# A change to a kernel

A Trainium2 kernel in raw Bass. Each change is traced through the code before it is run; then its result is given, and at the end why.

## The inputs

From the reference program:

~~~python
kernel_name = 'mk_adj_resnorm_d2_adj_512_050c91'
_drawn_inputs = setup_inputs
def setup_inputs(seed: int = 0):
    np.random.seed(seed)
    _w = jnp.asarray
    def _rec_inputs():
        import jax
        import jax.numpy as jnp
        _gk = jax.random.key(seed)
        x = -0.0002928 + 1 * jax.random.normal(jax.random.fold_in(_gk, 1), (3327, 512), jnp.float32)
        _a = jax.random.bernoulli(jax.random.fold_in(_gk, 2), 0.00961827, (3327, 3327))
        _af = _a.astype(jnp.float32)
        adj = _af
        return x, adj
    x, adj = _rec_inputs()
    def _L0_gnn_setup():
        import jax, jax.numpy as jnp
        import numpy as np
        N = 8192
        D = 512
        L = 2
        NEG_SLOPE = 0.01
        def _gat_layer(x, W, adj):
            proj = x @ W
            Wh, Ws = jnp.split(proj, 2, axis=-1)
            scores = Wh @ Ws.T
            a = jax.nn.softmax(scores, axis=-1) * adj
            out = a @ Wh
            out = out + x
            return jax.nn.leaky_relu(out, NEG_SLOPE)
        key = jax.random.key(seed)
        k1, k2, k3 = jax.random.split(key, 3)
        inputs = jax.random.normal(k1, (N, D), dtype=jnp.float32)
        adj = jax.random.randint(k2, (N, N), 0, 2).astype(jnp.float32)
        W_stack = jax.random.normal(k3, (L, D, 2 * D), dtype=jnp.float32) * (1.0 / np.sqrt(D))
        return {'inputs': inputs, 'adj': adj, 'W_stack': W_stack}
    _L0_gnn_all = _L0_gnn_setup()
    _L0_gnn_in = {k: v for k, v in _L0_gnn_all.items() if k in ('W_stack', )}
    del _L0_gnn_all
    def _L1_gnn_setup():
        import jax, jax.numpy as jnp
        import numpy as np
        def _bin_sign(v):
            return jnp.sign(v)
        def _bin_sign_z(v):
            return jnp.maximum(jnp.sign(v), 0.0)
        key = jax.random.key(seed)
        k1, k2, k3 = jax.random.split(key, 3)
        N, D_IN, D_OUT = (8192, 512, 512)
        x = jax.random.normal(k1, (N, D_IN), dtype=jnp.float32)
        support = jax.random.uniform(k2, (N, N), dtype=jnp.float32)
        weight = jax.random.normal(k3, (D_OUT, D_IN), dtype=jnp.float32)
        return {'x': x, 'support': support, 'weight': weight}
    _L1_gnn_all = _L1_gnn_setup()
    _L1_gnn_in = {k: v for k, v in _L1_gnn_all.items() if k in ('weight', )}
    del _L1_gnn_all
    return {
        "x": x,
        "adj": adj,
        "L0_gnn_W_stack": _L0_gnn_in["W_stack"],
        "L1_gnn_weight": _L1_gnn_in["weight"],
    }
def setup_inputs(seed=0):
    import zlib
    import numpy as np
    out = dict(_drawn_inputs(seed))
    spreads = {}
    factors = {}
    for name, (base, spread) in spreads.items():
        noise = np.random.default_rng([zlib.crc32(name.encode()), seed]).standard_normal(out[name].shape)
        drawn = base * np.exp(spread * noise) if base else spread * noise
        out[name] = jnp.asarray(drawn.astype(out[name].dtype))
    for name, factor in factors.items():
        out[name] = (out[name] * factor).astype(out[name].dtype)
    return out
~~~

## The kernel

This version passes the check below. Parts that the changes do not touch are left out, as marked.

~~~python
import math
from contextlib import ExitStack
import concourse.bass as bass
from concourse import mybir
from concourse.alu_op_type import AluOpType as ALU
ACT = mybir.ActivationFunctionType
F32 = mybir.dt.float32
F32R = mybir.dt.float32r
F16 = mybir.dt.float16
BF16 = mybir.dt.bfloat16
U16 = mybir.dt.uint16
U32 = mybir.dt.uint32
AX_X = mybir.AxisListType.X
REDUCE_MAX = bass.bass_isa.ReduceOp.max
P = 128
# ... lines 16 to 44 left out
        yield t, t % 4
def fixed(t):
    return isinstance(t, int)
def from_tile(t, first):
    return not fixed(t) or t >= first
def before_end(t, ahead, tiles):
    return not fixed(t) or t + ahead < tiles
def landed(t, b, transfers=1, ring=2):
    return (t - b) * (16 * transfers // ring) + 16 * transfers
class Chain:
    def __init__(self, engine, sem, per_tile=0):
        self.engine, self.sem, self.per_tile = engine, sem, per_tile
        self.base, self.done = 0, 0
    def tile(self, t):
        self.base, self.done = t * self.per_tile, 0
    def link(self, instruction):
        self.done += 1
        instruction.then_inc(self.sem, 1)
        self.engine.wait_ge(self.sem, self.base + self.done)
def build(nc, N, x, adj, adj_t, w_stack, weight, out):
    NP, D = x.shape
    T = NP // P
    DC = D // P
    J = T // 2
    LAYERS = w_stack.shape[0]
    assert T == 4 * WIDE + 2 and D == BANK
    with ExitStack() as whole:
        def sem(name):
            return whole.enter_context(nc.semaphore(name))
        def keep(name, shape, dt):
            return whole.enter_context(nc.sbuf_tensor(name, shape, dt))
        kept = {
            "scales": keep("scales", [P, 8], F32),
            "norms2": keep("norms2", [P, T], F32),
            "row_scale": keep("row_scale", [P, T], F32),
            "evict": keep("evict", [P, T], F32),
            "var_eps": keep("var_eps", [P, T], F32),
            "adj_low": keep("adj_low", [P, 2 * J * STEPS], F32),
        }
        sems = {name: sem(name) for name in (
            "w_loaded", "w_peak", "w_peak_all", "w_scale_ready", "w_hi", "w_split", "squared", "norm_peak", "norm_all",
            "norm_filled", "roots_ready", "row_scale_ready", "evict_ready", "x_hi", "x_lo", "rows_made", "rows_copied",
            "keys_summed", "queries_summed", "keys_hi", "keys_lo", "values_hi", "values_lo", "sums_hi", "sums_lo",
            "sums_stored", "products_made", "scores_copied", "scores_read", "shift_ready", "drop_ready", "drop_done",
            "exp_done", "masked", "probs_hi", "probs_split", "mixed", "accumulated", "x_used", "rows_done",
            "adj_checked", "pad_zeroed", "weight_loaded", "negative_made", "signs_made", "signs_turned",
            "above", "bits_turned", "sign_products", "products_kept", "products_stored")}
        sems.update({name: [sem(f"{name}{r}") for r in range(count)] for name, count in (
            ("x_loaded", 4), ("x_turned", 4), ("keys_turned", 2), ("adj_loaded", 3), ("row_loaded", 2), ("first_loaded", 2), ("stored", 2),
            ("project_chain", LAYERS), ("attend_chain", LAYERS), ("adj_cast", LAYERS))})
        sems["q_ready"] = [[sem(f"q_ready{b}{n}") for n in range(3)] for b in (0, 1)]
        sems["probs_ready"] = [[sem(f"probs_ready{b}{u}") for u in (0, 1)] for b in range(LAG)]
        x_mid = nc.dram_tensor("x_mid", [NP, D], F32, kind="Internal").ap()
        centred = nc.dram_tensor("centred", [NP, D], F32, kind="Internal").ap()
        adj_t16 = nc.dram_tensor("adj_t16", list(adj_t.shape), BF16, kind="Internal").ap()
        products_kept = nc.dram_tensor("products_kept", [NP, D], F16, kind="Internal").ap()
        s_rows = nc.dram_tensor("s_rows", [J * P, 4 * D], F16, kind="Internal").ap()
        layer_in = x
        with ExitStack() as s:
            values = s.enter_context(nc.sbuf_tensor("values", [P, T, 2, D], F16))
            keys_t = s.enter_context(nc.sbuf_tensor("keys_t", [P, 2, 7, 2, 2 * WIDE * P], F16))
            keys_last = s.enter_context(nc.sbuf_tensor("keys_last", [P, 2, DC, 2 * P], F16))
            for layer in range(LAYERS):
                last = layer == LAYERS - 1
                layer_out = centred if last else x_mid
                project(nc, sems, layer, layer_in, w_stack, kept, values, keys_t, keys_last, s_rows, T, DC, D)
                attend(nc, sems, layer, layer_in, x, adj, layer_out, kept, values, keys_t, keys_last, s_rows,
                       weight, products_kept, adj_t, adj_t16, N, NP, T, DC, D, last)
                layer_in = x_mid
        binary_layer(nc, sem, centred, products_kept, adj_t, adj_t16, out, kept, T, DC, D)
SCALE, KEY_SCALE_INV2, NEG_INV2, OUT_SCALE, W_SCALE = 0, 1, 2, 3, 4
B12, B11, B21, B22, T1, T2, T3, T4 = range(8)
A11, A12, A21, A22, S1, S2, S3, S4 = range(8)
def project(nc, sems, layer, x_in, w_stack, kept, values, keys_t, keys_last, s_rows, T, DC, D):
    scales, norms2, row_scale, evict = (kept[n] for n in ("scales", "norms2", "row_scale", "evict"))
    (w_loaded, w_peak, w_peak_all, w_scale_ready, w_hi, w_split, squared, norm_peak, norm_all, norm_filled, roots_ready,
     row_scale_ready, evict_ready) = (
        sems[n] for n in ("w_loaded", "w_peak", "w_peak_all", "w_scale_ready", "w_hi", "w_split", "squared",
                          "norm_peak", "norm_all", "norm_filled", "roots_ready", "row_scale_ready", "evict_ready"))
    x_loaded, x_turned = sems["x_loaded"], sems["x_turned"]
    x_hi, x_lo, rows_made, rows_copied, keys_summed, queries_summed = (
        sems[n] for n in ("x_hi", "x_lo", "rows_made", "rows_copied", "keys_summed", "queries_summed"))
    keys_hi, keys_lo, values_hi, values_lo, sums_hi, sums_lo = (
        sems[n] for n in ("keys_hi", "keys_lo", "values_hi", "values_lo", "sums_hi", "sums_lo"))
    keys_turned, sums_stored = sems["keys_turned"], sems["sums_stored"]
    own = sems["project_chain"][layer]
    W2 = w_stack.shape[2]
    H = D // 2
    J = T // 2
    RING, X_RING = 4, 3
    first_pair, first_tile = layer * J, layer * T
    def landed_turn(t):
        g = first_tile + t
        return 16 * (g // RING + 1)
    def turn_sem(t):
        return x_turned[(first_tile + t) % RING]
    def load_sem(i):
        return x_loaded[(first_pair + i) % RING]
    def landed_load(i):
        return 16 * ((first_pair + i) // RING + 1)
    with ExitStack() as s:
# ... lines 146 to 165 left out
        with nc.Block() as block:
            @block.sync
            def _(sp):
# ... lines 169 to 179 left out
                def turn_keys(i):
                    if i < J - 1:
                        for half, done in ((HI, keys_hi), (LO, keys_lo)):
                            sp.wait_ge(done, first_pair + i + 1)
                            sp.dma_start_transpose(
                                keys_t[:, half, :, :, i * P:(i + 1) * P].rearrange("p b c n -> p (b c) n"),
                                key_rows[:, half]).then_inc(keys_turned[half], 16)
                    else:
                        for half, done in ((HI, keys_hi), (LO, keys_lo)):
                            sp.wait_ge(done, first_pair + i + 1)
                            for two in (0, 1):
                                sp.dma_start_transpose(
                                    keys_last[:, half, :, two * P:(two + 1) * P],
                                    key_rows[:, half, two * D:(two + 1) * D]).then_inc(keys_turned[half], 16)
# ... lines 194 to 199 left out
                for i in range(J if layer == 0 else RING):
                    load_x(i)
                for i in range(J):
# ... lines 203 to 208 left out
                    if layer > 0 and i + RING < J:
                        load_x(i + RING)
                for i in range(J - 3, J):
                    turn_keys(i)
                    store_sums(i)
                for half in (HI, LO):
                    sp.wait_ge(keys_turned[half], 16 * (J + 1) * (layer + 1))
                sp.wait_ge(sums_stored, 16 * J * (layer + 1))
            @block.gpsimd
            def _(pool):
# ... lines 219 to 245 left out
                for i in range(J):
                    if i < J - 1:
# ... lines 248 to 250 left out
            def _(act):
# ... lines 252 to 260 left out
                def copy_rows(t, side):
# ... lines 262 to 264 left out
                    if side == 0:
# ... lines 266 to 268 left out
                        if i == J - 1 and two == 1:
# ... lines 270 to 281 left out
                def halve_keys(i):
                    act.wait_ge(rows_copied, 4 * (first_pair + i) + 3)
                    used = 4 if i == J - 1 else 7
                    if i < J - 1:
                        act.wait_ge(keys_summed, 4 * (first_pair + i + 1 - layer))
                    if i >= 1:
                        act.wait_ge(keys_turned[HI], 16 * (layer * (J + 1) + i))
# ... lines 289 to 318 left out
                for i in range(J):
# ... lines 320 to 327 left out
                halve_keys(J - 1)
                halve_sums(J - 1)
            @block.vector
            def _(dve):
# ... lines 332 to 341 left out
                def halve_keys(i):
                    used = 4 if i == J - 1 else 7
                    dve.wait_ge(keys_hi, first_pair + i + 1)
                    if i >= 1:
                        dve.wait_ge(keys_turned[LO], 16 * (layer * (J + 1) + i))
# ... lines 347 to 397 left out
                for i in range(J):
# ... lines 399 to 404 left out
                halve_keys(J - 1)
                halve_sums(J - 1)
# ... lines 407 to 426 left out
STEPS = 7
# ... lines 428 to 431 left out
def attend(nc, sems, layer, x_in, x_first, adj, rows_out, kept, values, keys_t, keys_last, s_rows,
           weight, products_out, adj_t, adj_t16, N, NP, T, DC, D, last_layer):
# ... lines 434 to 439 left out
    q_ready, adj_loaded, probs_ready = sems["q_ready"], sems["adj_loaded"], sems["probs_ready"]
    row_loaded, first_loaded, stored, own = (
        sems["row_loaded"], sems["first_loaded"], sems["stored"], sems["attend_chain"][layer])
    if last_layer:
        weight_loaded, negative_made, signs_made, signs_turned = (
            sems[n] for n in ("weight_loaded", "negative_made", "signs_made", "signs_turned"))
        above, bits_turned, sign_products, products_kept, products_stored = (
            sems[n] for n in ("above", "bits_turned", "sign_products", "products_kept", "products_stored"))
    adj_cast = sems["adj_cast"][layer]
    J = T // 2
    H = D // 2
    COLS = 2 * 2 * P
    first_pair = layer * J
    first_window = first_pair * STEPS
    windows = J * STEPS
# ... lines 455 to 460 left out
    def wide(w):
        return step_of(w) < WIDE
    def key_tiles(w):
        return 4 if wide(w) else 2
# ... lines 465 to 476 left out
    def late_tiles(w, *after):
        for u, steps in enumerate(after):
            i = (w - steps) // STEPS - 1
            if 0 <= i < J and (w - steps) % STEPS == 0:
                yield 2 * i + u, u
# ... lines 482 to 493 left out
    uses = 4 if last_layer else 2
    def used(i, n):
        return layer * 2 * J + uses * i + n
    with ExitStack() as s:
# ... lines 498 to 518 left out
        if last_layer:
# ... lines 520 to 524 left out
            product_rows = work[:].rearrange("p u d -> p (u d)").bitcast(F16).rearrange("p (u d) -> p u d", u=2)[:, :, 0:D]
# ... lines 526 to 538 left out
        def queries(i, block, half, c):
            places = {A11: 4 * half, A12: 4 * half + 2, A21: 8 + 4 * half, A22: 8 + 4 * half + 2}
            at = places[block] if block in places else 16 + 8 * half + 2 * (block - S1)
            return q_t[:, (first_pair + i) % 2, at + c, :]
        with nc.Block() as block:
            @block.sync
            def _(sp):
                def turn_queries(i):
                    if i >= 2:
                        sp.wait_ge(products_made, products_before(STEPS * (i - 1)))
                    if last_layer and i == 1:
                        sp.wait_ge(signs_made, 1)
                    b = (first_pair + i) % 2
                    for n, (rows, into) in enumerate((
                            (values[:, 2 * i].rearrange("p h d -> p (h d)"), q_t[:, b, 0:8]),
                            (s_rows[i * P:(i + 1) * P, :], q_t[:, b, 16:32]),
                            (values[:, 2 * i + 1].rearrange("p h d -> p (h d)"), q_t[:, b, 8:16]))):
                        sp.dma_start_transpose(into, rows).then_inc(q_ready[b][n], 16)
                def load_adj(w, u):
                    n = unit(w, u)
                    if (w, u) >= (1, 1):
                        sp.wait_ge(masked, n - ADJ_RING + 1)
                        if not last_layer:
                            sp.wait_ge(adj_checked, n - ADJ_RING + 1)
                    t = 2 * pair_of(w) + u
                    at = step_of(w) * COLS
                    sp.dma_start(adj_rows[:, n % ADJ_RING, 0:width(w)],
                                 adj[t * P:(t + 1) * P, at:at + width(w)]).then_inc(adj_loaded[n % ADJ_RING], 16)
                def turn_probs(w, u):
                    sp.wait_ge(probs_split, through(w, u))
                    if w >= LAG:
                        sp.wait_ge(mixed, through(w - LAG, u))
                    sp.dma_start_transpose(probs_t[:, turned_slot(w), u, 0:2 * key_tiles(w)],
                                           halves[:, unit(w, u) % HALF_RING, 0:2 * width(w)]).then_inc(probs_sem(w, u), 16)
                def load_x(i):
                    if i >= 1:
                        sp.wait_ge(x_used, used(i, 0))
                    for u in (0, 1):
                        t = 2 * i + u
                        sp.dma_start(x_rows[:, u], x_in[t * P:(t + 1) * P, :]).then_inc(row_loaded[u], 16)
                def load_first(i, u):
                    t = 2 * i + u
                    sp.wait_ge(x_used, used(i, u + 1))
                    sp.dma_start(x_rows[:, u], x_first[t * P:(t + 1) * P, :]).then_inc(first_loaded[u], 16)
                def store(t):
                    sp.wait_ge(rows_done, layer * T + t + 1)
                    sp.dma_start(rows_out[t * P:(t + 1) * P, :], work[:, t % 2]).then_inc(stored[t % 2], 16)
                def turn_bits(t):
                    sp.wait_ge(above, t + 1)
                    if t >= 1:
                        sp.wait_ge(sign_products, t)
                    sp.dma_start_transpose(bits_t[:], bits[:]).then_inc(bits_turned, 16)
                def store_products(t):
                    sp.wait_ge(products_kept, t + 1)
                    sp.dma_start(products_out[t * P:(t + 1) * P, :], product_rows[:, t % 2]).then_inc(products_stored, 16)
                turn_queries(0)
                load_adj(0, 0)
                load_adj(0, 1)
                load_adj(1, 0)
                if last_layer:
                    sp.dma_start(weight_rows.rearrange("p (r n) -> p r n", n=D),
                                 weight.rearrange("(r p) n -> p r n", p=P)).then_inc(weight_loaded, 16)
                for w in range(windows + STEPS + 2):
                    i, step = pair_of(w), step_of(w)
                    if 0 <= w - 1 < windows:
                        turn_probs(w - 1, 0)
                        if w < windows:
                            load_adj(w, 1)
                        turn_probs(w - 1, 1)
                        if w + 1 < windows:
                            load_adj(w + 1, 0)
                    if last_layer and w == 1:
                        for q in range(DC):
                            sp.wait_ge(signs_made, 1)
                            sp.dma_start_transpose(signs_t[:, :, q * P:(q + 1) * P],
                                                   sign_rows[:, q * D:(q + 1) * D]).then_inc(signs_turned, 16)
                    if step == 2 and i + 1 < J:
                        turn_queries(i + 1)
                    if 1 <= i <= J and step == 0:
                        load_x(i - 1)
                    if last_layer:
# ... lines 620 to 629 stand in the diff
                            store(t)
                for b in (0, 1):
                    sp.wait_ge(stored[b], 16 * J * (layer + 1))
                if last_layer:
                    sp.wait_ge(products_stored, 16 * T)
            @block.tensor
            def _(pe):
                def strassen(w, name, q_block, k_block, first):
                    cols = slice(step_of(w) * 2 * P, (step_of(w) + 1) * 2 * P)
                    for c in range(2):
                        for n, (qh, kh) in enumerate(passes):
                            last = pe.matmul(bank(w, name), queries(pair_of(w), q_block, qh, c),
                                             keys_t[:, kh, k_block, c, cols],
                                             start=(first and c == 0 and n == 0), stop=(c == 1 and n == 2),
                                             skip_group_check=not first)
                    last.then_inc(products_made, 1)
                def plain(w, name, u):
                    for c in range(DC):
                        for n, (qh, kh) in enumerate(passes):
                            last = pe.matmul(bank(w, name), queries(pair_of(w), (A11, A12, A21, A22)[2 * u + c // 2], qh, c % 2),
                                             keys_last[:, kh, c, :],
                                             start=(c == 0 and n == 0), stop=(c == DC - 1 and n == 2))
                    last.then_inc(products_made, 1)
                def mix(w, u, piece):
                    if not 0 <= w < windows:
                        return
                    tiles = key_tiles(w)
                    if piece == 0:
                        if w >= 1:
                            pe.wait_ge(accumulated, through(w - 1, u))
                        pe.wait_ge(probs_sem(w, u), landed_probs(w))
                    for j in range(piece * tiles // 2, (piece + 1) * tiles // 2):
                        for n, (ph, vh) in enumerate(passes):
                            last = pe.matmul(p_out[:, u], probs_t[:, turned_slot(w), u, ph * tiles + j, :],
                                             values[:, 4 * step_of(w) + j, vh, :],
                                             start=(j == 0 and n == 0), stop=(j == tiles - 1 and n == 2))
                    if piece == 1:
                        last.then_inc(mixed, 1)
                def free(w, reads):
                    if w >= 2:
                        pe.wait_ge(scores_read, reads_before(w - 2) + (reads if wide(w - 2) else 2))
                def sign_product(t, w):
                    if t == 0:
                        pe.wait_ge(signs_turned, 16 * DC)
                    pe.wait_ge(bits_turned, 16 * (t + 1))
                    if 0 <= w - LAG - 1 < windows:
                        pe.wait_ge(accumulated, through(w - LAG - 1, 1))
                    if t >= 1:
                        pe.wait_ge(products_kept, t)
                    for c in range(DC):
                        last = pe.matmul(p_out[:, 1], bits_t[:, c, :], signs_t[:, c],
                                         start=(c == 0), stop=(c == DC - 1))
                    last.then_inc(sign_products, 1)
                for w in range(windows + STEPS + 2):
# ... lines 684 to 690 stand in the diff
                        pass
                    elif wide(w):
                        if step == 0:
                            pe.wait_ge(q_ready[b][0], landed_q)
                        free(w, 3)
                        strassen(w, SET_A, A11, B11 - 1, True)
                        free(w, 1)
                        strassen(w, SET_B, A12, B21 - 1, True)
                    else:
                        free(w, 3)
                        plain(w, SET_A, 0)
                    mix(w - LAG, 0, 0)
                    if w < windows and wide(w):
                        if step == 0:
                            pe.wait_ge(q_ready[b][1], landed_q)
                        pe.wait_ge(scores_copied, copies_before(w) + 1)
                        strassen(w, SET_A, S2, T2 - 1, False)
                        free(w, 4)
                        strassen(w, SET_E, S1, T1 - 1, True)
                    mix(w - LAG, 0, 1)
                    if w < windows and wide(w):
                        pe.wait_ge(scores_copied, copies_before(w) + 2)
                        strassen(w, SET_A, S3, T3 - 1, False)
                    elif w < windows:
                        free(w, 4)
                        plain(w, SET_B, 1)
                    for t, at in made_now:
                        pe.wait_ge(products_kept, t + 1)
                    mix(w - LAG, 1, 0)
                    mix(w - LAG, 1, 1)
                    if w < windows and wide(w):
                        if step == 0:
                            pe.wait_ge(q_ready[b][2], landed_q)
                        pe.wait_ge(scores_copied, copies_before(w) + 3)
                        strassen(w, SET_A, A22, T4 - 1, False)
                        pe.wait_ge(scores_read, reads_before(w) + 2)
                        strassen(w, SET_E, S4, B22 - 1, False)
            @block.scalar
            def _(act):
                def copy_scores(w, n):
                    if not (w < windows and wide(w)):
                        return
                    made, u, odd = ((1, 0, 0), (3, 0, 1), (5, 1, 1))[n]
                    act.wait_ge(products_made, products_before(w) + made)
                    if w >= 2:
                        act.wait_ge(probs_split, through(w - 2, 1))
                    act.activation(quarter(w, u, odd), as_quarter(bank(w, SET_A)), ACT.Copy).then_inc(scores_copied, 1)
                def exps(w):
                    act.wait_ge(shift_ready, first_window + w + 1)
                    if w >= LAG + 1:
                        act.wait_ge(accumulated, through(w - LAG - 1, 1))
                    for u in (0, 1):
                        piece = row[:, slot(w), u, 0:valid(w)]
                        act.activation(piece, piece, ACT.Exp, bias=shift[:, slot(w), u:u + 1],
                                       scale=scales[:, KEY_SCALE_INV2:KEY_SCALE_INV2 + 1],
                                       accum_out=sums[:, sum_slot(w), u:u + 1]).then_inc(exp_done, 1)
                    if step_of(w) > 0:
                        act.wait_ge(drop_ready, drops_to(w))
                        act.activation(factor[:, sum_slot(w)], drop[:, slot(w)], ACT.Exp).then_inc(drop_done, 1)
                def halve(w, u):
                    n = unit(w, u)
                    act.wait_ge(masked, n + 1)
                    if (w, u) >= (1, 1):
                        v, e = (w - 2, 1) if u == 0 else (w - 1, 0)
                        act.wait_ge(probs_sem(v, e), landed_probs(v))
                    act.activation(halves[:, n % HALF_RING, 0:width(w)], row[:, slot(w), u, 0:width(w)],
                                   ACT.Copy, scale=PROB_SCALE).then_inc(probs_hi, 1)
                def keep_product(t):
                    act.wait_ge(sign_products, t + 1)
                    act.wait_ge(stored[t % 2], 16 * (first_pair + t // 2 + 1))
                    act.activation(product_rows[:, t % 2], p_out[:, 1], ACT.Copy).then_inc(products_kept, 1)
# ... lines 762 to 768 stand in the diff
                    copy_scores(w, 1)
                    if 0 <= w - 1 < windows:
                        halve(w - 1, 0)
                        halve(w - 1, 1)
                    copy_scores(w, 2)
            @block.gpsimd
            def _(pool):
                for w in range(windows):
                    if step_of(w) == WIDE and valid(w) < width(w):
                        pool.wait_ge(pad_zeroed, first_pair + pair_of(w) + 1)
                    for u in (0, 1):
                        n = unit(w, u)
                        pool.wait_ge(adj_loaded[n % ADJ_RING], 16 * (n // ADJ_RING + 1))
                        pool.wait_ge(exp_done, n + 1)
                        piece = row[:, slot(w), u, 0:width(w)]
                        pool.tensor_tensor(piece, piece, adj_rows[:, n % ADJ_RING, 0:width(w)],
                                           ALU.mult).then_inc(masked, 1)
                    if step_of(w) in CAST_STEPS:
                        n = (first_pair + pair_of(w)) * len(CAST_STEPS) + CAST_STEPS.index(step_of(w))
                        pool.dma_start(adj_t16[n * CAST_ROWS:(n + 1) * CAST_ROWS, :],
                                       adj_t[n * CAST_ROWS:(n + 1) * CAST_ROWS, :]).then_inc(adj_cast, 16)
                pool.wait_ge(adj_cast, 16 * J * len(CAST_STEPS))
            @block.vector
            def _(dve):
                chain = Chain(dve, own)
                def read_sum(w, u, odd, name):
                    dve.tensor_tensor_reduce(quarter(w, u, odd), quarter(w, u, odd), as_quarter(bank(w, name)),
                                             1.0, LOWEST, ALU.add, ALU.max,
                                             peaks[:, slot(w), u, 1 - odd:2 - odd]).then_inc(scores_read, 1)
                def read_first(w):
                    dve.wait_ge(scores_copied, copies_before(w) + 1)
                    dve.wait_ge(products_made, products_before(w) + 2)
                    read_sum(w, 0, 0, SET_B)
                def read_second(w):
                    dve.wait_ge(scores_copied, copies_before(w) + 3)
                    dve.wait_ge(products_made, products_before(w) + 5)
                    read_sum(w, 1, 1, SET_E)
                def read_rest(w):
                    if wide(w):
                        dve.wait_ge(products_made, products_before(w) + 6)
                        dve.tensor_scalar(quarter(w, 1, 0), as_quarter(bank(w, SET_A)), 1.0, LOWEST, ALU.mult, ALU.max,
                                          accum_out=peaks[:, slot(w), 1, 1:2]).then_inc(scores_read, 1)
# ... lines 811 to 818 left out
                        if valid(w) < width(w):
                            dve.memset(row[:, slot(w), :, valid(w):width(w)], 0.0).then_inc(pad_zeroed, 1)
                def make_shift(w):
                    b, step = slot(w), step_of(w)
                    among = slice(0, 2) if step == 0 else slice(0, 3) if wide(w) else slice(1, 3)
                    dve.wait_ge(scores_read, reads_before(w) + (4 if wide(w) else 2))
                    chain.link(dve.reduce_max(peaks[:, 1 - b, :, 2], peaks[:, b, :, among], AX_X))
                    dve.tensor_scalar(shift[:, b], peaks[:, 1 - b, :, 2], scales[:, NEG_INV2:NEG_INV2 + 1], None,
                                      ALU.mult).then_inc(shift_ready, 1)
                    if step > 0:
                        dve.wait_ge(shift_ready, first_window + w + 1)
                        dve.tensor_tensor(drop[:, b], shift[:, b], shift[:, 1 - b], ALU.subtract).then_inc(drop_ready, 1)
                def split(w, u):
                    n = unit(w, u)
                    half = halves[:, n % HALF_RING]
                    dve.wait_ge(probs_hi, n + 1)
                    dve.scalar_tensor_tensor(out=half[:, width(w):2 * width(w)], in0=row[:, slot(w), u, 0:width(w)],
                                             scalar=PROB_SCALE, in1=half[:, 0:width(w)],
                                             op0=ALU.mult, op1=ALU.subtract).then_inc(probs_split, 1)
                def add_total(w):
                    dve.wait_ge(exp_done, through(w, 1))
                    if step_of(w) == 0:
                        chain.link(dve.tensor_copy(total[:], sums[:, sum_slot(w)]))
                    else:
                        dve.wait_ge(drop_done, drops_to(w))
                        chain.link(dve.tensor_tensor(total[:], total[:], factor[:, sum_slot(w)], ALU.mult))
                        chain.link(dve.tensor_tensor(total[:], total[:], sums[:, sum_slot(w)], ALU.add))
                def accumulate(w, u):
                    dve.wait_ge(mixed, through(w, u))
                    if step_of(w) == 0:
                        dve.tensor_copy(acc[:, u], p_out[:, u]).then_inc(accumulated, 1)
                    else:
                        dve.wait_ge(accumulated, through(w - 1, u))
                        dve.scalar_tensor_tensor(out=acc[:, u], in0=acc[:, u], scalar=factor[:, sum_slot(w), u:u + 1],
                                                 in1=p_out[:, u], op0=ALU.mult, op1=ALU.add).then_inc(accumulated, 1)
                def add_rows(i):
                    dve.wait_ge(accumulated, through(STEPS * i + WIDE, 1))
                    chain.link(dve.reciprocal(r[:, 0:2], total[:]))
                    chain.link(dve.tensor_scalar(r[:, 2:4], r[:, 0:2], scales[:, OUT_SCALE:OUT_SCALE + 1], None, ALU.mult))
                    if last_layer and i == 0:
                        dve.wait_ge(signs_turned, 16 * DC)
                    for u in (0, 1):
                        dve.wait_ge(row_loaded[u], 16 * (first_pair + i + 1))
                        if i >= 1:
                            dve.wait_ge(stored[u], 16 * (first_pair + i))
                            if last_layer:
                                dve.wait_ge(products_stored, 16 * (2 * i - 1 + u))
                        dve.scalar_tensor_tensor(out=work[:, u], in0=acc[:, u], scalar=r[:, 2 + u:3 + u],
                                                 in1=x_rows[:, u], op0=ALU.mult, op1=ALU.add).then_inc(x_used, 1)
                def make_y(i, u):
                    t = 2 * i + u
                    g = layer * T + t
                    y = work[:, u]
                    dve.wait_ge(x_used, used(i, u + 1))
                    if not last_layer:
                        dve.scalar_tensor_tensor(out=y, in0=y, scalar=SLOPE, in1=y,
                                                 op0=ALU.mult, op1=ALU.max).then_inc(rows_done, 1)
                        dve.wait_ge(rows_done, g + 1)
                        chain.link(dve.tensor_tensor_reduce(squares[:], y, y, 1.0, 0.0,
                                                            ALU.mult, ALU.add, norms2[:, t:t + 1]))
                    else:
                        chain.link(dve.scalar_tensor_tensor(out=y, in0=y, scalar=SLOPE, in1=y,
                                                            op0=ALU.mult, op1=ALU.max))
                        dve.wait_ge(first_loaded[u], 16 * (i + 1))
                        dve.tensor_tensor(y, y, x_rows[:, u], ALU.add).then_inc(x_used, 1)
                        dve.wait_ge(x_used, used(i, u + 3))
                        chain.link(dve.bn_stats(stats[:, 0:6], y))
                        dve.memset(waited[:], 0.0)
                        chain.link(dve.bn_aggr(stats[:, 6:8], stats[:, 0:6]))
                        chain.link(dve.tensor_scalar(var_eps[:, t:t + 1], stats[:, 7:8], EPS, None, ALU.add))
                        dve.tensor_scalar(y, y, stats[:, 6:7], None, ALU.subtract).then_inc(rows_done, 1)
                        dve.wait_ge(rows_done, g + 1)
                        if t >= 1:
                            dve.wait_ge(bits_turned, 16 * t)
                        dve.tensor_scalar(bits[:], y, 0.0, None, ALU.is_gt).then_inc(above, 1)
                def check_adj(w, u):
                    n = unit(w, u)
                    dve.wait_ge(adj_loaded[n % ADJ_RING], 16 * (n // ADJ_RING + 1))
                    words = adj_rows[:, n % ADJ_RING, 0:width(w)].bitcast(U16).rearrange("p (c two) -> p two c", two=2)
                    dve.reduce_max(adj_low[:, n:n + 1], words[:, 0], AX_X).then_inc(adj_checked, 1)
                def make_signs():
                    dve.wait_ge(weight_loaded, 16)
                    dve.tensor_scalar(negative, weight_rows, 0.0, None, ALU.is_lt).then_inc(negative_made, 1)
                    dve.wait_ge(negative_made, 1)
                    dve.scalar_tensor_tensor(out=sign_rows, in0=weight_rows, scalar=0.0, in1=negative,
                                             op0=ALU.is_gt, op1=ALU.subtract).then_inc(signs_made, 1)
                for w in range(windows + STEPS + 2):
                    i, step = pair_of(w), step_of(w)
                    if 0 <= w - 1 < windows:
                        read_rest(w - 1)
                        make_shift(w - 1)
                    if w < windows and wide(w):
                        read_first(w)
                    if not last_layer and 0 <= w - 1 < windows:
                        check_adj(w - 1, 0)
                        check_adj(w - 1, 1)
                    if last_layer and w == 1:
# ... lines 916 to 932 stand in the diff
    var_eps, adj_low = kept["var_eps"], kept["adj_low"]
    names = ("roots", "rstd_made", "low_bits_found", "low_bits_max",
             "low_bits_ready", "adj_hi_made", "adj_lo_made", "sums_done", "var_made", "std_made",
             "rows_done", "dve_chain", "products_wide")
    (roots, rstd_made, low_bits_found, low_bits_max,
     low_bits_ready, adj_hi_made, adj_lo_made, sums_done, var_made, std_made,
     rows_done, own, products_wide) = (sem(f"{n}_b") for n in names)
    CHUNK = ceil_div(T, 4)
    chunks = [slice(i * CHUNK, min(T, (i + 1) * CHUNK)) for i in range(4)]
    products_loaded = [sem(f"products_loaded{i}_b") for i in range(4)]
    adj_loaded, y_loaded, stored = (
        [sem(f"{n}{b}_b") for b in (0, 1)] for n in ("adj_loaded", "y_loaded", "stored"))
    adj16_loaded = [sem(f"adj16_loaded{r}_b") for r in range(4)]
    LINKS = 5
    with ExitStack() as s:
        def sb(name, shape, dt):
            return s.enter_context(nc.sbuf_tensor(f"{name}_b", shape, dt))
        def ps(name, shape, dt):
            return s.enter_context(nc.psum_tensor(f"{name}_b", shape, dt))
        products = sb("products", [P, T, D], F16)
        products_r = sb("products_r", [P, T, D], F32R)
        root = sb("root", [P, T], F32)
        rstd = sb("rstd", [P, T], F32)
        flag = sb("flag", [P, 2], F32)
        has_low = sb("has_low", [P, 1], mybir.dt.int32)
        adj16 = sb("adj16", [P, 4, T * P], BF16)
        adj_raw = sb("adj_raw", [P, 1, T * P], F32)
        adj_hi = sb("adj_hi", [P, 1, T * P], F32R)
        adj_lo = sb("adj_lo", [P, 1, T * P], F32R)
        y_in = sb("y_in", [P, 2, D], F32)
        work = sb("work", [P, 2, D], F32)
        y_rows = sb("y_rows", [P, 2, D], F32)
        stats = sb("stats", [P, 2, 8], F32)
        std = sb("std", [P, 2, 4], F32)
        waited = sb("waited", [P, 1], F32)
        p_out = ps("p_out", [P, 2, BANK], F32)
        def by_low_bits(engine, body):
            engine.wait_ge(low_bits_ready, 1)
            low = engine.value_load(has_low[0:1, 0:1], min_val=0, max_val=LOW_BITS)
            with engine.If(low > 0):
                body(True)
            with engine.Else():
                body(False)
        with nc.Block() as block:
            @block.sync
            def _(sp):
                def load_adj16(t, r):
                    sp.dma_start(adj16[:, r], adj_t16[bass.ds(t * P, P), :]).then_inc(adj16_loaded[r], 16)
                def tiles_of(split):
                    if split:
                        for t, b in row_tiles(sp, T):
                            if from_tile(t, 1):
                                sp.wait_ge(adj_lo_made, t)
                            sp.dma_start(adj_raw[:, 0], adj_t[bass.ds(t * P, P), :]).then_inc(adj_loaded[0], 16)
# ... lines 987 to 1028 left out
            def _(act):
# ... lines 1030 to 1032 left out
                def copy_hi(t):
                    act.wait_ge(adj_loaded[0], 16 * (t + 1))
# ... lines 1035 to 1039 left out
                def tiles_of(split):
                    for t, b in row_tiles(act, T):
# ... lines 1042 to 1046 left out
                        act.dma_start(out[bass.ds(t * P, P), :], y_rows[:, b]).then_inc(stored[b], 16)
# ... lines 1048 to 1050 left out
                for b in (0, 1):
                    act.wait_ge(stored[b], 16 * (T // 2))
            @block.vector
            def _(dve):
# ... lines 1055 to 1064 left out
                def tiles_of(split):
# ... lines 1066 to 1070 left out
                    for t, b in row_tiles(dve, T):
# ... lines 1072 to 1085 left out
                        if from_tile(t, 2):
                            dve.wait_ge(stored[b], landed(t - 2, b))
# ... lines 1088 to 1118 left out
~~~

## The check

Each version is built for the chip and then run in the instruction-level simulator with its race detector on. The run must end, and the outputs must be finite and agree with the reference within bounds. A version can fail by a data race, a semaphore race, a deadlock, NaN or inf, wrong values, a read of memory that it has not written, or a refusal by the build. The simulator fills memory that was never written with NaN and refuses most reads of bytes that still belong to an earlier tile. The race detector takes semaphore waits and drains, with what follows from them, as order. Queue order serves between TensorE's matmuls and transposes, except in the row-tile case below; on another engine it does not order a compute instruction's write after an earlier compute instruction's read, whatever the distance. It also counts as data races, when nothing orders them, two engines on one PSUM bank and 32-partition quadrant, reads included; two matmuls from different row tiles of one tiling mode into one bank and quadrant; and two Pool instructions in which different Q7 cores both read or both write the same 16 partitions, the cores being counted from each operand's start partition. A wait on an engine's compute instruction covers its earlier compute instructions. Most reads of SBUF or PSUM bytes last written under another tensor's name are refused, padding included.

## Change 1, to the kernel above

~~~diff
--- before.py
+++ after.py
@@ -620,10 +620,10 @@
                         if 1 <= i <= J and step == 3:
                             load_first(i - 1, 0)
                             load_first(i - 1, 1)
-                        for t, at in late_tiles(w, 4, 6):
+                        for t, at in late_tiles(w, 5, 6):
                             store(t)
                             turn_bits(t)
-                        for t, at in late_tiles(w, 6, 8):
+                        for t, at in late_tiles(w, 7, 8):
                             store_products(t)
                     else:
                         for t, at in late_tiles(w, 3, 4):
@@ -684,7 +684,7 @@
                     i, step = pair_of(w), step_of(w)
                     b = (first_pair + i) % 2
                     landed_q = 16 * ((first_pair + i) // 2 + 1)
-                    made_now = list(late_tiles(w, 6, 8)) if last_layer else []
+                    made_now = list(late_tiles(w, 7, 8)) if last_layer else []
                     for t, at in made_now:
                         sign_product(t, w)
                     if w >= windows:
@@ -762,7 +762,7 @@
                 for w in range(windows + STEPS + 2):
                     i, step = pair_of(w), step_of(w)
                     copy_scores(w, 0)
-                    for t, at in late_tiles(w, 6, 8) if last_layer else ():
+                    for t, at in late_tiles(w, 7, 8) if last_layer else ():
                         keep_product(t)
                     if 0 <= w - 1 < windows:
                         exps(w - 1)
@@ -916,17 +916,17 @@
                         make_signs()
                     if i >= 1 and step == 3 and i <= J:
                         add_rows(i - 1)
-                    for t, u in late_tiles(w, 4, 6) if last_layer else late_tiles(w, 3, 4):
+                    for t, u in late_tiles(w, 5, 6) if last_layer else late_tiles(w, 3, 4):
                         make_y(t // 2, u)
                     if 0 <= w - 1 < windows:
                         split(w - 1, 0)
                     if 0 <= w - LAG < windows:
                         add_total(w - LAG)
                         accumulate(w - LAG, 0)
+                    if w < windows and wide(w):
+                        read_second(w)
                     if 0 <= w - 1 < windows:
                         split(w - 1, 1)
-                    if w < windows and wide(w):
-                        read_second(w)
                     if 0 <= w - LAG < windows:
                         accumulate(w - LAG, 1)
 def binary_layer(nc, sem, centred, products_in, adj_t, adj_t16, out, kept, T, DC, D):
~~~

### Trace

1. Hunks in order. SP: `store`/`turn_bits` go from offsets (4, 6) to (5, 6), and `store_products` from (6, 8) to (7, 8). PE: `made_now`, which drives `sign_product` and the later `products_kept` wait, goes to (7, 8). ACT: `keep_product` goes to (7, 8). DVE: `make_y` goes to (5, 6) in the last layer, and `read_second(w)` moves ahead of `split(w - 1, 1)`. Touched: work/product_rows, bits, bits_t, p_out[:,1], row, peaks, SET_E. No shape changes.

2. Trip counts. T = 3328/128 = 26, so WIDE = 6, J = 13, windows = 91 and w runs 0..99. Offset 7 gives pair 0 at w=14 and pair 12 at w=98; offset 8 gives 15 and 99. At w=7, `late_tiles` computes i=-1 and yields nothing. All 26 tiles appear once, in ascending order, on every engine.

3. LAG's definition is left out. `add_rows(i)` at w=7i+10 waits for `through(STEPS * i + WIDE, 1)`, made at 7i+6+LAG, so LAG ≤ 3. The step-0 accumulate at 7i+7+LAG must not overwrite acc before that, so LAG = 3.

4. Does SP block forever? Pair 0: at w=12 DVE runs `make_y(0)` and SP issues `turn_bits(0)`. At w=13 DVE's `make_y(0,1)` needs bits_turned 16, which is supplied. SP's `turn_bits(1)` at w=13 needs sign_products ≥ 1, now made at the start of PE's w=14. PE's w=13 consumes probs of window 10, turned by SP at w=11. `sign_product(0,14)` needs `accumulated` through (10,1), from DVE's w=13. That follows split(12,1), which needs halve(12,1), masked(12,1) and probs (11,0). The mask's adjacency was loaded in SP's w=12, and `turn_probs(11,0)` was issued there too. Nothing requires SP's w=14, so the new one-window block resolves.

5. PE and ACT at w=14. `copy_scores(14,0)` precedes `keep_product(0)` and needs product 1. PE makes it after sign_product, with queries requested at w=9. PE later waits products_kept 1, before mix(11,1). `keep_product(0)` needs stored[0], whose store was issued at w=12. No cycle appears. Last trips: `turn_bits(25)` at w=97 waits for `sign_product(24)` at w=98, which PE reaches without SP.

6. Could p_out[:,1] collide? sign_product waits through (w-4,1), so DVE has left the bank. PE's `pe.wait_ge(products_kept, t + 1)` holds mix(w-3,1,0) until ACT has read. At w=98, 94 ≥ 91 skips the accumulated wait. However, bits_turned 400 follows `above` from make_y(24) at DVE's w=96, later than accumulate(90,1) at w=93, and a wait on that instruction covers it.

7. work is overlaid by product_rows. `keep_product(t)` waits for stored[t%2] and for sign_products, which follows `above` and therefore every DVE read of that row. The next write is `add_rows(i)`, needing products_stored 16*(2i-1+u). The stores are issued at 7i+7 and 7i+8, before w=7i+10, and carry exactly those counts. The two stores share one semaphore without an intervening completion wait. The Trainium skill's DMA page warns that partial increments of two DMAs in flight can fill a count. The old offsets had the same missing wait; the gap falls from two windows to one, each holding many matmuls, so some doubt stays.

8. bits and bits_t: DVE waits `bits_turned, 16 * t` before rewriting bits, and SP waits `sign_products, t` before rewriting bits_t. x_used still counts two from add_rows and one per make_y. `load_x` at 7i+14 needs 4i+4, reached at 7i+13. stats and waited are separated by the rows_done wait.

9. Moved `read_second(w)`: does its wait need split(w-1,1)? It needs scores_copied +3 and products_made +5. Of the splits, `copy_scores(w,2)` waits only for that through (w-2,1), done a window earlier, and it follows halve(w-1,1), which needs probs (w-2,0), already turned. PE's S3 needs copy +2 and mix(w-3,0). Neither awaits split(w-1,1), so no deadlock.

10. Data of the move: read_second uses row slot(w), split uses slot(w-1), the other slot. Its peaks columns were last read by make_shift(w-2) or an earlier make_shift, chain-linked. scores_read, probs_split and accumulated keep their own increment orders. The narrow `read_rest` body is partly left out; make_shift's scores_read wait in the preceding window covers the older split anyway. At offset 3, the step-0 accumulate follows add_total's chain link, which covers add_rows' reads of acc.

11. Weighing: both reorderings keep producers reachable. The riskiest new arrangement is SP waiting at offset 6 for a sign product made at offset 7; it closes because `sp.wait_ge(sign_products, t)` needs only work SP has already fed. The residual risk is the shared products_stored count. A pass is expected.

Verdict before the run: it passes the check (chance of passing: 88 in 100).

### Result

The version failed with a semaphore race.

~~~text
SemaphoreRace: DVE (I-30947) waits for semaphore $150 products_stored >= 368, which can be met by SP (I-18353) (incremented it to 368) and also by SP (I-18355) (incremented it to 384): on hardware the wait may pass after either.
~~~

## Trying a fix

Step 7 found this fault: its `16*(2i-1+u)` at i = 12, u = 0 is the DVE wait for 368. SP I-18353 and I-18355 are the stores for t = 22 and t = 23, and the second lacks a wait for the first one's completion.

~~~diff
--- before.py
+++ after.py
@@ -591,4 +591,6 @@
                 def store_products(t):
                     sp.wait_ge(products_kept, t + 1)
+                    if t >= 1:
+                        sp.wait_ge(products_stored, 16 * t)
                     sp.dma_start(products_out[t * P:(t + 1) * P, :], product_rows[:, t % 2]).then_inc(products_stored, 16)
                 turn_queries(0)
~~~

Before store t is issued, SP sees all t earlier stores complete, so the increment to 384 follows the increments that the wait for 368 counts. Every other pair gains the same order. The new wait needs only transfers SP has already issued, so it closes no cycle, and the final count of 16 * T is unchanged. A second race from the shifted offsets, hidden so far, is the remaining risk, and a small one. Chance of passing: 90 in 100.

The patched version passed the check.

The run confirms that `sp.wait_ge(products_stored, 16 * t)` closes the race and creates no deadlock; the patched version was not run on a chip. The patch cures the fault and keeps every shifted offset. It gives up having two product stores in flight. For even t the wait adds nothing, since `add_rows` already waits for all earlier stores before that product is kept. No hunk was tested alone.

## Why change 1 failed

The deciding rule, from the Trainium skill's DMA page, is that two DMAs in flight on one semaphore can fill each other's count. Before the change, `turn_probs(90, u)` followed t=22's store on SP, and DVE's wait for `accumulated` through window 90 depended on it. Likely the checker counted that as cover. In the changed version the increment to 384 comes neither after DVE's wait for 368 nor after the completion of t=22's store. The DMA engines finish independently, so on a chip one engine's increments for both stores can stand in for those of an engine that lags. DVE could then overwrite `work[:, 0]` while t=22's store still reads it.

The trace in hindsight. Step 7 reached the right place and let it go: "The old offsets had the same missing wait; the gap falls from two windows to one". It took matmul time for protection, and did not ask what tells DVE that the earlier store landed. The last trip answers: windows = 91, so the last `turn_probs` is issued at w=91. Offset 6 put t=22's store ahead of it, at w=90. Offset 7 puts the store behind it and behind `load_x(12)`, with only t=23's store following before DVE's wait.

Step 7 also said the stores carry "exactly those counts"; a matching total does not say which DMA supplied it. Step 11 then ranked the shared count as residual and the SP sign-product wait as riskiest. The patched version keeps that sign-product wait and passes with one completion wait added. The deadlock counts in steps 2, 4 and 5 agree with the printed offsets.

To carry over. When several DMAs raise one semaphore, check for each wait on it that every increment it does not count comes after the wait, or after the increments it does count, unless the waiter already knows that the transfers it counts have landed. If a moved transfer relied on later transfers for its cover, check every trip, the last included, where those transfers may have stopped. Elapsed work proves nothing, and neither does a matching total that an increment it does not count can fill.
